# A change to a kernel

A Trainium2 kernel in raw Bass for eight cores. Each change is traced through the code before it is run; then its result is given, and at the end why.

## The inputs

From the reference program:

~~~python
kernel_name = 'mk_adj_resnorm_d1_adj_r2_7f86a3'
~~~

The reference program's inputs, by name, type and shape, before any split over the cores:

~~~text
x: float32 [4096, 128]
adj: float32 [4096, 4096]
L0_gnn_gat_W: float32 [3, 128, 128]
L0_gnn_gat_a: float32 [3, 256, 1]
L0_gnn_edge_Wih: float32 [384, 128]
L0_gnn_edge_Whh: float32 [384, 128]
L0_gnn_edge_bih: float32 [384]
L0_gnn_edge_bhh: float32 [384]
L0_gnn_node_Wih: float32 [384, 128]
L0_gnn_node_Whh: float32 [384, 128]
L0_gnn_node_bih: float32 [384]
L0_gnn_node_bhh: float32 [384]
~~~

## The kernel

This version passes the check below. Parts that the changes do not touch are left out, as marked.

~~~python
import numpy as np
from contextlib import ExitStack
import concourse.bass as bass
import concourse.mybir as mybir
from concourse.alu_op_type import AluOpType as ALU
CORES = 8
P = 128
N = 4096
T = N // P
R = N // CORES
RT = R // P
HEADS = 3
G3 = 3 * P
ALPHA = 0.2
NEG_INF = -9.0e15
EPS = 1e-5
DC = 3
CC = 3
NC = DC + CC * RT
UT = DC + CC
GN = 10
GX = GN - RT
CLASSES = 1 + RT
FIRST = CLASSES
TABD = P + R
TABC = P + P
PIECES = 4
PB = T // PIECES
PJ = PB * P
HB = T // 2
RC = CLASSES * HB
QB = 8
QUARTERS = T // QB
PARTS = 3
EC = HEADS * PARTS
EK = EC + PARTS
ECN = EC + PARTS
BIG = 3.0e38
CPACK = 4 * P + 2 * RC + T + 5 + G3 + 2 * HEADS + 12 + T
RB = 5
MR = 4
SKIP = 2 * N
# ... lines 43 to 46 left out
ACT = mybir.ActivationFunctionType
AX = mybir.AxisListType
def build(nc, d, out):
    ctx = ExitStack()
    with ctx:
        def sb(name, shape, dt=fp32):
            return ctx.enter_context(nc.sbuf_tensor(name, shape, dt))
        def sem(name):
            return ctx.enter_context(nc.semaphore(name))
        e_dram = nc.dram_tensor("e_rows", (2 * HEADS, N), fp32, kind="Internal").ap()
# ... lines 57 to 59 left out
        def within(pack, first, size, parts=0):
            x = pack[:, first:first + size]
            return x.rearrange("p (a b) -> p a b", a=parts) if parts else x
# ... lines 63 to 66 left out
        WT = within(cpack, C0 + T + 5, G3, HEADS)
# ... lines 68 to 72 left out
        W = within(lpack, 0, G3, HEADS)
# ... lines 74 to 77 left out
        identb = sb("identb", [P, P], bf16)
# ... lines 79 to 87 left out
        XH = sb("XH", [P, 2, R])
# ... lines 89 to 113 left out
        BIASD = sb("BIASD", [P, DC, R], bf16)
        BIASC = sb("BIASC", [P, CC * RT, P], bf16)
# ... lines 116 to 148 left out
        def at(start, size):
            return arena[:, start:start + size]
        def at16(start, size):
            return arena[:, start:start + size // 2].bitcast(bf16)
# ... lines 153 to 157 left out
        EARLY = 5 * N + MR * (QB * P // 2)
# ... lines 159 to 164 left out
        TAB = 7 * N + N // 2
        tabd = at(TAB, DC * TABD).rearrange("p (c f) -> p c f", f=TABD)
        tabc = at(TAB + DC * TABD, RT * CC * TABC).rearrange("p (c f) -> p c f", f=TABC)
        SC = [at(2 * N + k * R, R) for k in range(6)]
        SE = [at(2 * N + (11 + k) * R, R) for k in (0, 1, 2, 3, 0, 0)]
        gsum, yc, yo, EN, SN = (at(2 * N + (6 + k) * R, R) for k in range(5))
        yc, yo = (y.rearrange("p (t f) -> p t f", f=P) for y in (yc, yo))
        ST = at(6 * N, R)
        NS = at(6 * N + 2 * R, HEADS * R).rearrange("p (h i) -> p h i", h=HEADS)
# ... lines 174 to 182 left out
        psum = ctx.enter_context(nc.psum_tensor("psum", [P, 8, 512], fp32))
        bank = [psum[:, i, :] for i in range(8)]
        b16 = lambda i: bank[i].bitcast(bf16)
        EB, MISC, TB, NSB = 2, 3, (4, 5, 6), 7
        ARG = (5, 6)
        COUNT, RANK, TOTAL, PB7 = 4, 5, 6, 7
        list_of = (bank[MISC][:, 0:2 * FIRST], bank[PB7][:, 0:2 * (NC - FIRST)])
        self_of = (bank[PB7][:, 64:64 + FIRST * EC], bank[PB7][:, 128:128 + (NC - FIRST) * EC])
        COLS = (slice(0, FIRST), slice(FIRST, NC))
# ... lines 192 to 197 left out
        s_diag, s_neg, s_cnt, s_cls, s_tot, s_totb, s_rank, s_ranked, s_offmm, s_off, s_lval, s_onehot, s_list, s_idx = map(sem, (
            "s_diag", "s_neg", "s_cnt", "s_cls", "s_tot", "s_totb", "s_rank", "s_ranked", "s_offmm", "s_off", "s_lval", "s_onehot", "s_list", "s_idx"))
        s_u, s_ue, s_hn, s_xh, s_p6, s_p6e, s_psplit, s_memp, s_self, s_selfr, s_bconst = map(sem, (
            "s_u", "s_ue", "s_hn", "s_xh", "s_p6", "s_p6e", "s_psplit", "s_memp", "s_self", "s_selfr", "s_bconst"))
# ... lines 202 to 208 left out
        FIN = ("egates", "etanh", "ez", "eb", "epre", "en", "enew", "ngates", "ntanh", "nz", "nb", "npre", "nn", "nnew",
# ... lines 210 to 215 left out
        CH = [(None, 0), *((t, 0) for t in range(RT)), (None, 1), (None, 2), *((t, q) for t in range(RT) for q in range(1, CC))]
# ... lines 217 to 219 left out
        DENSE = [c for c in range(NC) if dense(c)]
# ... lines 221 to 223 left out
        def tab_of(c):
            return tabd[:, CH[c][1], :] if dense(c) else tabc[:, own_of(c), :]
        def tabx(c):
            return tab_of(c)[:, 0:P]
        def adj_of(c):
            return tab_of(c)[:, P:P + R] if dense(c) else tab_of(c)[:, P:2 * P]
        def own_cols(c):
            return iota[:, :, :].rearrange("p t i -> p (t i)") if dense(c) else iota[:, tile_of(c), :]
        def bias_all(c):
            return BIASD[:, CH[c][1], :] if dense(c) else BIASC[:, own_of(c), :]
        def bias_of(c, t):
            return BIASD[:, CH[c][1], t * P:(t + 1) * P] if dense(c) else BIASC[:, own_of(c), :]
        def adj_tile(c, t):
            return tab_of(c)[:, P + t * P:P + (t + 1) * P] if dense(c) else tab_of(c)[:, P:2 * P]
        def on_act(c, q):
            return q % 2 == 1
        def evictions(c, q):
            own = on_act(c, q)
            return s_eva if own else s_evd, sum(on_act(*divmod(k, QUARTERS)) == own for k in range(QUARTERS * c + q + 1))
        GROUPS = [*((t, 0, [DENSE[0], first_of(t)]) for t in range(RT)),
                  (2, 1, DENSE[1:]), (3, 1, DENSE[1:]),
# ... lines 245 to 249 left out
        MISC_OF = {2: 0, 3: 1, 4: 2, 5: 3, 7: 4, 8: 5, 9: 6, 11: 7, 13: 8, NC: 9}
        UNITS = [(i, t, u, c) for i, (t, k, chunks) in enumerate(GROUPS) for u, c in enumerate(chunks)]
# ... lines 252 to 256 left out
        end_of = lambda i: sum(size_of(k) for k in range(i + 1))
        accs = lambda n: sum(not starts(k) for k in range(n + 1))
        arg_bank = lambda n: bank[ARG[n % 2]][:, 0:G3]
        SLOT = {}
        for n_, at_ in enumerate([(4, 1), (4, 2), (5, 1), (5, 2), (6, 1), (6, 2), (7, 2), (7, 3), (9, 1), (9, 2), (10, 1), (10, 2),
                                  (11, 1), (11, 2), (12, 1), (12, 2), (13, 1), (13, 2), (14, 1), (14, 2)]):
            SLOT[at_] = n_
        TAIL = len(SLOT)
        FIRST_OUT = {(5, 1): 0, (6, 1): 1, (7, 1): 2, (8, 2): 3}
        SCALED = {9: 4, 10: 5, 12: 6, 14: 7}
        FINISHED = {10: 4, 11: 5, 13: 6}
        DIVIDED = {14: 0}
        EVENTS = [("a", 4), ("a", 5), ("a", 6), ("n", 0), ("a", 7), ("a", 8), ("n", 1), ("a", 9), ("n", 2), ("n", 3)]
        event = lambda kind, t: EVENTS.index((kind, t)) + 1
        LATE = EVENTS.index(("a", GN - 2))
        SPREAD = [TB[0]] * LATE + [EB, TB[0], EB, EB, ARG[0]]
        spread_bank = lambda kind, t: by_head(bank[SPREAD[event(kind, t) - 1]][:, 0:G3])
        NBC, NSET = 7 + RT, 8 + HEADS
        ALL = slice(0, R)
        HALF = [slice(k * R // 2, (k + 1) * R // 2) for k in range(2)]
        HT = RT // 2
        EDGE_BANKS = (0, 1, 0)
        SUM_BANK = (4, 3)
        NODE_BANKS = ((0, 1, SUM_BANK[0]), (6, 2, SUM_BANK[1]))
        part_of = lambda b, i: bank[b][:, 0:i.stop - i.start]
        def gate_x(b, k, j, i):
            return nc.tensor.matmul(part_of(b, i), Wh[:, k, j * P:(j + 1) * P], ownT[:, i], start=True, stop=False)
        def gate_in(b, k, j, src, i, first=False):
            return nc.tensor.matmul(part_of(b, i), Wi[:, k, j * P:(j + 1) * P], src[:, i], start=first, stop=True)
        def reset_act(act, k, s, pre, banks, i, n):
            S = SC if k else SE
            act.wait_ge(s[pre + "gates"], 3 * n + 1)
            nc.scalar.activation(S[0][:, i], part_of(banks[0], i), ACT.Tanh, scale=0.5, bias=gb[:, k, 0:1]).then_inc(s[pre + "tanh"], 1)
        def update_act(act, k, s, pre, banks, i, n):
            S = SC if k else SE
            act.wait_ge(s[pre + "gates"], 3 * n + 2)
            nc.scalar.activation(S[1][:, i], part_of(banks[1], i), ACT.Tanh, scale=0.5, bias=gb[:, k, 1:2]).then_inc(s[pre + "z"], 1)
            act.wait_ge(s[pre + "z"], n + 1)
            nc.scalar.activation(S[2][:, i], S[1][:, i], ACT.Identity, scale=-0.5, bias=half[:, 0:1]).then_inc(s[pre + "b"], 1)
        def gates_act(act, k, s, pre, banks, i, n):
            reset_act(act, k, s, pre, banks, i, n)
            update_act(act, k, s, pre, banks, i, n)
        def cand_act(act, k, s, pre, i, n):
            S = SC if k else SE
            act.wait_ge(s[pre + "pre"], n + 1)
            nc.scalar.activation(S[5][:, i], S[4][:, i], ACT.Tanh, bias=gb[:, k, 2:3]).then_inc(s[pre + "n"], 1)
        def cand_dve(dve, link, k, s, pre, banks, i, n):
            S = SC if k else SE
            dve.wait_ge(s[pre + "tanh"], n + 1)
            nc.vector.scalar_tensor_tensor(S[4][:, i], S[0][:, i], 1.0, XH[:, k, i], ALU.add, ALU.mult)
            dve.wait_ge(s[pre + "z"], n + 1)
            link(nc.vector.scalar_tensor_tensor(S[3][:, i], S[1][:, i], 1.0, ownT[:, i], ALU.add, ALU.mult))
            dve.wait_ge(s[pre + "gates"], 3 * n + 3)
            nc.vector.tensor_tensor(S[4][:, i], S[4][:, i], part_of(banks[2], i), ALU.add).then_inc(s[pre + "pre"], 1)
        def new_dve(dve, link, s, pre, dest, i, n):
            S = SC if pre == "n" else SE
            dve.wait_ge(s[pre + "n"], n + 1)
            dve.wait_ge(s[pre + "b"], n + 1)
            link(nc.vector.tensor_tensor(S[4][:, i], S[5][:, i], S[2][:, i], ALU.mult))
            nc.vector.scalar_tensor_tensor(dest[:, i], S[3][:, i], 0.5 if pre == "e" else 1.0, S[4][:, i], ALU.mult, ALU.add).then_inc(s[pre + "new"], 1)
        def edge_gate(s, j):
            b = EDGE_BANKS[j]
            if j < 2:
                gate_x(b, 0, j, ALL)
            gate_in(b, 0, j, ST, ALL, first=(j == 2)).then_inc(s["egates"], 1)
        def heads_sum(t):
            k, q = divmod(t, HT)
            for h in range(HEADS):
                last = nc.tensor.matmul(bank[SUM_BANK[k]][:, q * P:(q + 1) * P], W[:, h, :], NS[:, h, t * P:(t + 1) * P], start=(h == 0), stop=(h == HEADS - 1))
            return last
        def node_x(k):
            r, z, _ = NODE_BANKS[k]
            gate_x(r, 1, 0, HALF[k])
            gate_x(z, 1, 1, HALF[k])
        def node_in(pe, s, k):
            r, z, cand = NODE_BANKS[k]
            pe.wait_ge(s["sn"], k + 1)
            gate_in(r, 1, 0, SN, HALF[k]).then_inc(s["ngates"], 1)
            gate_in(z, 1, 1, SN, HALF[k]).then_inc(s["ngates"], 1)
            gate_in(cand, 1, 2, SN, HALF[k], first=True).then_inc(s["ngates"], 1)
        def node_gates(pe, s, k):
            node_x(k)
            node_in(pe, s, k)
        def result_rows(pe, s, k):
            pe.wait_ge(s["nnew"], k + 1)
            for q in range(HT):
                t = HT * k + q
                last = nc.tensor.transpose(bank[SUM_BANK[k]][:, q * P:(q + 1) * P], gsum[:, t * P:(t + 1) * P], ident[:, :])
            last.then_inc(s["tr"], 1)
        def node_in_act(act, s, k):
            act.wait_ge(s["wsum"], k + 1)
            nc.scalar.activation(SN[:, HALF[k]], part_of(SUM_BANK[k], HALF[k]), ACT.Copy, scale=1.0 / HEADS).then_inc(s["sn"], 1)
        def node_act(act, s, k):
            gates_act(act, 1, s, "n", NODE_BANKS[k], HALF[k], k)
        def deviation(act, s, k):
            act.wait_ge(s["y"], k + 1)
            nc.scalar.activation(rstd[:, HT * k:HT * (k + 1)], mv[:, HT * k:HT * (k + 1), 1], ACT.Sqrt, bias=eps[:, 0:1]).then_inc(s["sq"], 1)
        def node_cand(dve, link, s, k):
            cand_dve(dve, link, 1, s, "n", NODE_BANKS[k], HALF[k], k)
        def node_new(dve, link, s, k):
            dve.wait_ge(s["enew"], 1)
            nc.vector.scalar_tensor_tensor(SC[3][:, HALF[k]], SC[3][:, HALF[k]], 0.5, EN[:, HALF[k]], ALU.mult, ALU.add)
            new_dve(dve, link, s, "n", gsum, HALF[k], k)
        def moments(dve, link, s, k):
            dve.wait_ge(s["tr"], k + 1)
            mine = range(HT * k, HT * (k + 1))
            for t in mine:
                last = nc.vector.scalar_tensor_tensor(yc[:, t, :], bank[SUM_BANK[k]][:, (t - HT * k) * P:(t - HT * k + 1) * P], owndiag[:, t:t + 1], ownx[:, t, :], ALU.mult, ALU.add)
            link(last)
            for t in mine:
                last = nc.vector.bn_stats(st6[:, t, :], yc[:, t, :])
            link(last)
            for t in mine:
                last = nc.vector.bn_aggr(mv[:, t, :], st6[:, t, :])
            last.then_inc(s["y"], 1)
        def normalize(dve, link, s, k):
            dve.wait_ge(s["sq"], k + 1)
            link(nc.vector.reciprocal(rstd[:, HT * k:HT * (k + 1)], rstd[:, HT * k:HT * (k + 1)]))
            for t in range(HT * k, HT * (k + 1)):
                last = nc.vector.tensor_scalar(yo[:, t, :], yc[:, t, :], mv[:, t, 0:1], rstd[:, t:t + 1], ALU.subtract, ALU.mult)
            last.then_inc(s["norm"], 1)
        def store(sp, s):
            rows_ = out.rearrange("(t p) f -> p t f", p=P)
            for k in range(2):
                sp.wait_ge(s["norm"], k + 1)
                sp.dma_start(rows_[:, HT * k:HT * (k + 1), :], yo[:, HT * k:HT * (k + 1), :]).then_inc(s["out"], 16)
            sp.wait_ge(s["out"], 32)
        def rest(eng, run):
            eng.wait_ge(s_flag, 1)
            found = eng.value_load(flag[0:1, 0:1], min_val=0, max_val=1)
            eng.wait_ge(f["out"], 32)
            with eng.If(found > 0):
                run()
        @block.sync
        def _(sp):
            sp.dma_start(cpack[:, :], d["cpack"]).then_inc(s_const, 16)
            own = d["adj"][0:R, :].rearrange("(t p) j -> p t j", p=P)
            def piece(s):
                sp.dma_start(prow[s], own[:, :, s * PJ:(s + 1) * PJ]).then_inc(piece_in[s], 16)
            def features(k):
                sp.dma_start(xT[:, k * N // 2:(k + 1) * N // 2], d["xT"][:, k * N // 2:(k + 1) * N // 2]).then_inc(xT_in[k], 16)
# ... lines 398 to 408 left out
            def general():
# ... lines 410 to 420 left out
                for t in range(RT):
# ... lines 422 to 424 left out
                    for h in range(HEADS):
                        if t or h:
                            sp.wait_ge(g["att"], t * HEADS + h)
                        sp.dma_start(gEp, e_dram[h:h + 1, :].to_broadcast([P, N])).then_inc(g["ep"], 16)
                        sp.dma_start(gEm, e_dram[HEADS + h:HEADS + h + 1, :].to_broadcast([P, N])).then_inc(g["ep"], 16)
                store(sp, gf)
            rest(sp, general)
        @block.gpsimd
        def _(pool):
# ... lines 434 to 454 left out
            def gather_tab(c):
                if c >= RB:
                    pool.wait_ge(s_bias, c - RB + 1)
                src = d["tab"] if dense(c) else d[f"tab{tile_of(c)}"]
                pool.indirect_dma_start(tab_of(c), None, src, bass.IndirectOffsetOnAxis(gidx[:, c:c + 1], axis=0),
                                        bounds_check=last, oob_is_err=False).then_inc(tab_in[c % RB], 16)
            def gather_rows(c):
                if c >= RB:
                    pool.wait_ge(s_tr, QUARTERS * (c - RB + 1))
                    pool.wait_ge(s_nrow, 2 * (c - RB + 1))
                elif c:
                    pool.wait_ge(s_cnt, c)
                    pool.wait_ge(s_neg, c)
                pool.indirect_dma_start(crow(c), None, d["adj"], bass.IndirectOffsetOnAxis(gidx[:, c:c + 1], axis=0),
                                        bounds_check=last, oob_is_err=False).then_inc(adj_in[c % RB], 16)
            pool.wait_ge(s_zero, 2)
            pool.wait_ge(s_idx, 2)
            for c in range(NC):
                if c == FIRST:
                    pool.wait_ge(s_idx, 4)
                gather_tab(c)
                gather_rows(c)
        @block.vector
        def _(dve):
            count = [0]
            def link(ins):
                ins.then_inc(dve_done, 1)
                count[0] += 1
                dve.wait_ge(dve_done, count[0])
            def mark(ins):
                ins.then_inc(dve_done, 1)
                count[0] += 1
                return count[0]
            dve.wait_ge(s_const, 16)
            nc.vector.tensor_copy(identb[:, :], ident).then_inc(s_bconst, 1)
            nc.vector.tensor_copy(trib[:, :], tri).then_inc(s_bconst, 1)
            nc.vector.tensor_copy(lowb[:, :], low).then_inc(s_bconst, 1)
            nc.vector.tensor_copy(selhb[:, :, :], selc[0:EK, :].unsqueeze(2).to_broadcast([EK, HEADS, P])).then_inc(s_bconst, 1)
            nc.vector.tensor_copy(hib[:, :], hival).then_inc(s_bconst, 1)
            nc.vector.tensor_scalar(loops[:, :], diagT, 0.0, None, ALU.is_gt).then_inc(s_bconst, 1)
            for t in range(RT):
                nc.vector.tensor_scalar(iota[:, t, :], lanes0, float(t * P), None, ALU.add).then_inc(s_bconst, 1)
            nc.vector.tensor_copy(iota_sb, lanes0.unsqueeze(2).to_broadcast([P, P, HB])).then_inc(s_bconst, 1)
            dve.wait_ge(piece_in[0], 16)
            for t in range(RT):
# ... lines 500 to 502 left out
            def classes(j):
                dve.wait_ge(s_cnt, 2 * (j + 1))
                link(nc.vector.tensor_scalar(need4[:, j, :, :].rearrange("p b t -> p (b t)"), bank[COUNT][:, j * HB * RT:(j + 1) * HB * RT], 0.0, None, ALU.is_gt))
                link(nc.vector.tensor_reduce(tiles[:, j, :], need4[:, j, :, :], AX.X, ALU.add))
                m = mark(nc.vector.tensor_scalar(single[:, j, :], tiles[:, j, :], 1.0, None, ALU.is_equal))
                nc.vector.tensor_scalar(cls[:, j, 0, :], tiles[:, j, :], 1.0, None, ALU.is_gt).then_inc(s_cls, 1)
                dve.wait_ge(dve_done, m)
                nc.vector.tensor_tensor(cls[:, j, 1:CLASSES, :], need4[:, j, :, :].rearrange("p b t -> p t b"),
                                        single[:, j, :].unsqueeze(1).to_broadcast([P, RT, HB]), ALU.mult).then_inc(s_cls, 1)
            def total(j):
                dve.wait_ge(s_tot, j + 1)
                nc.vector.tensor_copy(totals[0:RC, j:j + 1], bank[TOTAL][0:RC, j:j + 1]).then_inc(s_totb, 1)
            def members(into, val, j, parts):
                flat = into.rearrange("p k q b -> p (k q) b")
                wide = [P, CLASSES, parts.stop - parts.start, HB]
                link(nc.vector.tensor_tensor(into, cls[:, j, :, :].unsqueeze(2).to_broadcast(wide), part_q[:, parts, j, :].unsqueeze(1).to_broadcast(wide), ALU.mult))
                nc.vector.tensor_tensor(val[:, 0, :, :], flat, hib[:, j * HB:(j + 1) * HB].unsqueeze(1).to_broadcast([P, flat.shape[1], HB]), ALU.mult).then_inc(s_lval, 1)
                nc.vector.tensor_scalar(val[:, 1, :, :], flat, lane, None, ALU.mult).then_inc(s_lval, 1)
            def members2(j):
                members(member2[:, j, :, :, :], listval2[:, j, :, :, :], j, slice(1, CC))
            def ranked(j):
                dve.wait_ge(s_rank, j + 1)
                link(nc.vector.tensor_tensor(ranks[:, :, :], bank[RANK][:, j * RC:(j + 1) * RC].rearrange("p (k b) -> p k b", b=HB), cls[:, j, :, :], ALU.mult))
                nc.vector.tensor_reduce(rank[:, j, :], ranks[:, :, :].rearrange("p k b -> p b k"), AX.X, ALU.add).then_inc(s_ranked, 1)
                dve.wait_ge(s_ranked, j + 1)
                nc.vector.tensor_scalar(turn[:, 0, :], rank[:, j, :], float(P), None, ALU.is_ge)
                nc.vector.tensor_scalar(part_q[:, 0, j, :], rank[:, j, :], float(P), None, ALU.is_lt)
                nc.vector.tensor_scalar(part_q[:, 2, j, :], rank[:, j, :], 2.0 * P, None, ALU.is_ge)
                link(nc.vector.tensor_scalar(turn[:, 1, :], rank[:, j, :], 2.0 * P, None, ALU.is_ge))
                nc.vector.tensor_tensor(part_q[:, 1, j, :], turn[:, 0, :], turn[:, 1, :], ALU.subtract)
                link(nc.vector.scalar_tensor_tensor(slot[:, :], turn[:, 0, :], -float(P), rank[:, j, :], ALU.mult, ALU.add))
                m = mark(nc.vector.scalar_tensor_tensor(slotb[:, :], turn[:, 1, :], -float(P), slot[:, :], ALU.mult, ALU.add))
                if j == 0:
                    members(member1[:, :, :].unsqueeze(2), listval1[:, :, :, :], 0, slice(0, 1))
                dve.wait_ge(dve_done, m)
                hb = HB // 2
                for k in range(2):
                    mine = slice(k * hb, (k + 1) * hb)
                    nc.vector.tensor_tensor(onehot[:, :, j * HB + k * hb:j * HB + (k + 1) * hb], iota_sb[:, :, mine],
                                            slotb[:, mine].unsqueeze(1).to_broadcast([P, P, hb]), ALU.is_equal).then_inc(s_onehot, 1)
            def numbered(j):
                n = COLS[j].stop - COLS[j].start
                dve.wait_ge(s_list, j + 1)
                block_, lane_ = list_of[j][:, 0:n], lanes[:, COLS[j]]
                link(nc.vector.tensor_copy(lane_, list_of[j][:, n:2 * n]))
                nc.vector.scalar_tensor_tensor(gidx[:, COLS[j]], block_, float(SKIP), lane_, ALU.add, ALU.add).then_inc(s_idx, 1)
                nc.vector.scalar_tensor_tensor(selfidx[:, COLS[j]], block_, selfoff, lane_, ALU.add, ALU.add).then_inc(s_idx, 1)
            def own_projections(j):
                if j == 0:
                    wide = [P, HB, FIRST, EC]
                    nc.vector.tensor_tensor(memP1, member1[:, :, :].rearrange("p k b -> p b k").unsqueeze(3).to_broadcast(wide),
                                            own9[:, 0:HB, :].unsqueeze(2).to_broadcast(wide), ALU.mult).then_inc(s_memp, 1)
                else:
                    wide = [P, HB, NC - FIRST, EC]
                    for k in range(2):
                        last = nc.vector.tensor_tensor(memP2[:, k * HB:(k + 1) * HB], member2[:, k, :, :, :].rearrange("p k q b -> p b (k q)").unsqueeze(3).to_broadcast(wide),
                                                       own9[:, k * HB:(k + 1) * HB, :].unsqueeze(2).to_broadcast(wide), ALU.mult)
                    last.then_inc(s_memp, 1)
            def own_read(j):
                dve.wait_ge(s_self, j + 1)
                nc.vector.tensor_reduce(selfP[:, COLS[j], :], self_of[j].rearrange("p (c h v) -> p c h v", h=HEADS, v=PARTS), AX.X, ALU.add).then_inc(s_selfr, 1)
            def split3(parts, val, rest_, done):
                link(nc.vector.tensor_copy(parts[0], val))
                link(nc.vector.tensor_tensor(rest_, val, parts[0], ALU.subtract))
                link(nc.vector.tensor_copy(parts[1], rest_))
                nc.vector.tensor_tensor(parts[2], rest_, parts[1], ALU.subtract).then_inc(done, 1)
            dve.wait_ge(s_set, NSET)
            dve.wait_ge(s_bconst, NBC)
            classes(0)
            total(0)
            ranked(0)
            numbered(0)
            dve.wait_ge(s_offmm, 1)
            nc.vector.tensor_scalar(off1[:, :], bank[TOTAL][:, 8:8 + RC], float(P), None, ALU.max).then_inc(s_off, 1)
            members2(0)
            dve.wait_ge(s_p6, 2)
            nc.vector.tensor_copy(P6[:, :, :].rearrange("p t k -> p (t k)"), bank[PB7][:, 0:T * 2 * HEADS]).then_inc(s_p6e, 1)
            dve.wait_ge(s_p6e, 1)
            heads9 = P9[:, :, 0:EC].rearrange("p t (h v) -> p t h v", v=PARTS)
            split3([heads9[:, :, :, v] for v in range(PARTS)], P6[:, :, 0:HEADS], Prest[:, :, 0:HEADS], s_psplit)
            dve.wait_ge(s_psplit, 1)
            link(nc.vector.tensor_tensor(own9[:, :, :], P9[:, :, 0:EC], loops[:, :].unsqueeze(2).to_broadcast([P, T, EC]), ALU.mult))
            own_projections(0)
            def prepare(c):
                dve.wait_ge(tab_in[c % RB], 16 * (c // RB + 1))
                if c == 0:
                    dve.wait_ge(s_idx, 2)
                if c == FIRST:
                    dve.wait_ge(s_idx, 4)
                return mark(nc.vector.scalar_tensor_tensor(adj_of(c), own_cols(c), selfidx[:, c:c + 1], adj_of(c), ALU.not_equal, ALU.mult))
            def bias(c, prepared):
                dve.wait_ge(dve_done, prepared)
                nc.vector.tensor_scalar(bias_all(c), adj_of(c), 0.0, NEG_INF, ALU.is_equal, ALU.mult).then_inc(s_bias, 1)
            def evict(c, q):
                n = QUARTERS * c + q
                dve.wait_ge(s_tr, n + 1)
                if n >= MR:
                    dve.wait_ge(s_e, n - MR + 1)
                nc.vector.tensor_scalar(maskT[n % MR].rearrange("p b s -> p (b s)"), b16(n % 2), BIG, 1.0, ALU.mult, ALU.min).then_inc(s_evd, 1)
            def linear(c):
                dve.wait_ge(s_e, QUARTERS * (c + 1))
                nc.vector.tensor_reduce(lin[:, c, :], bank[EB][:, 0:ECN].rearrange("p (h v) -> p h v", v=PARTS), AX.X, ALU.add).then_inc(s_eread, 1)
                dve.wait_ge(s_selfr, 1 if c < FIRST else 2)
                dve.wait_ge(s_bias, c + 1)
                dve.wait_ge(s_eread, c + 1)
                return mark(nc.vector.tensor_tensor(full[:, c, :], lin[:, c, 0:HEADS], selfP[:, c, :], ALU.subtract))
            def leaky(c, prev):
                dve.wait_ge(dve_done, prev)
                return mark(nc.vector.scalar_tensor_tensor(e[:, c, :], full[:, c, :], ALPHA, full[:, c, :], ALU.mult, ALU.max))
            def part(c, v, prev):
                dve.wait_ge(dve_done, prev)
                into = esplit[:, c % 2, 0:EC].rearrange("p (h v) -> p h v", v=PARTS)
                if v == 0:
                    if c >= 2:
                        dve.wait_ge(s_misc, c - 1)
                    return mark(nc.vector.tensor_copy(into[:, :, 0], e[:, c, :]))
                if v == 1:
                    return mark(nc.vector.tensor_copy(into[:, :, 1], erest[:, c % 2, :]))
                nc.vector.tensor_tensor(into[:, :, 2], erest[:, c % 2, :], into[:, :, 1], ALU.subtract).then_inc(s_esp, 1)
            def left(c, prev):
                dve.wait_ge(dve_done, prev)
                return mark(nc.vector.tensor_tensor(erest[:, c % 2, :], e[:, c, :], esplit[:, c % 2, 0:EC].rearrange("p (h v) -> p h v", v=PARTS)[:, :, 0], ALU.subtract))
            def chunk_max(c):
                dve.wait_ge(s_t, c + 1)
                if dense(c):
                    nc.vector.tensor_reduce(cmax[:, :, :, column(0, c)].rearrange("p t h -> p h t"),
                                            psum[:, TB[0]:TB[-1] + 1, :].rearrange("p h (t s) -> p h t s", s=P), AX.X, ALU.max).then_inc(s_max, 1)
                else:
                    nc.vector.tensor_reduce(cmax[:, tile_of(c), :, column(tile_of(c), c)], bank[TB[0]][:, 0:G3].rearrange("p (h s) -> p h s", s=P), AX.X, ALU.max).then_inc(s_max, 1)
            def group_max(i):
                t, k, chunks = GROUPS[i]
                dve.wait_ge(s_max, chunks[-1] + 1)
                link(nc.vector.tensor_reduce(mraw[:, i, :], cmax[:, t, :, 0:width(i)], AX.X, ALU.max))
                link(nc.vector.tensor_scalar(mneg[:, i, :], mraw[:, i, :], NEG_INF / 2, -1.0, ALU.max, ALU.mult))
                if k:
                    nc.vector.tensor_tensor(mdif[:, i - RT, :], mneg[:, i, :], mneg[:, group(t, k - 1), :], ALU.subtract).then_inc(s_dif, 1)
                if i >= 2:
                    dve.wait_ge(s_misc, 1 + [m for m in MISC_OF if MISC_OF[m] == i - 2][0])
                split3([msplit[:, i % 2, :, EC + v] for v in range(PARTS)], mneg[:, i, :], mrest[:, i, :], s_msp)
            def weigh(n):
                i, t, u, c = UNITS[n]
                dve.wait_ge(s_p, n + 1)
                if n >= 2:
                    dve.wait_ge(s_num, n - 1)
                nc.vector.tensor_tensor(wgt[n % 2], pex[n % 4], adj_tile(c, t).unsqueeze(1).to_broadcast([P, HEADS, P]), ALU.mult).then_inc(s_w, 1)
                if u == 1:
                    if i >= 2:
                        dve.wait_ge(s_den, i - 1)
                    nc.vector.tensor_tensor(acc[i % 2], pex[(n - 1) % 4], pex[n % 4], ALU.add).then_inc(s_acc, 1)
                elif u:
                    dve.wait_ge(s_acc, accs(n - 1))
                    nc.vector.tensor_tensor(acc[i % 2], acc[i % 2], pex[n % 4], ALU.add).then_inc(s_acc, 1)
            def mine(t):
                return NS[:, :, t * P:(t + 1) * P]
            def scaled(i):
                t, k, _ = GROUPS[i]
                dve.wait_ge(s_alpha, i - RT + 1)
                dve.wait_ge(s_dread, t + 1)
                dve.wait_ge(s_raw, group(t, k - 1) + 1)
                nc.vector.tensor_tensor(den1[:, t, :], den1[:, t, :], alpha[:, i - RT, :], ALU.mult)
                dve.wait_ge(s_spread, event("a", i))
                nc.vector.tensor_tensor(mine(t), mine(t), spread_bank("a", i), ALU.mult).then_inc(s_norm, 1)
            def finished(i):
                t = GROUPS[i][0]
                dve.wait_ge(s_norm, event("a", i))
                dve.wait_ge(s_den, i + 1)
                if not is_final(i):
                    link(nc.vector.tensor_tensor(den1[:, t, :], bank[NSB][:, G3:G3 + HEADS], den1[:, t, :], ALU.add))
                    nc.vector.tensor_tensor(mine(t), mine(t), by_head(bank[NSB][:, 0:G3]), ALU.add).then_inc(s_raw, 1)
                    return
                link(nc.vector.tensor_tensor(den[:, t, :], bank[NSB][:, G3:G3 + HEADS], den1[:, t, :], ALU.add))
                link(nc.vector.tensor_scalar(den[:, t, :], den[:, t, :], 1e-30, None, ALU.max))
                nc.vector.reciprocal(rden[:, t, :], den[:, t, :]).then_inc(s_rcp, 1)
                nc.vector.tensor_tensor(mine(t), mine(t), by_head(bank[NSB][:, 0:G3]), ALU.add).then_inc(s_raw, 1)
            def divided(t):
                dve.wait_ge(s_raw, final_of(t) + 1)
                dve.wait_ge(s_spread, event("n", t))
                nc.vector.tensor_tensor(mine(t), mine(t), spread_bank("n", t), ALU.mult).then_inc(s_norm, 1)
            bias(0, prepare(0))
            for c in range(NC):
# ... lines 683 to 690 left out
                    m = linear(c - 1)
                if c - 1 in MISC_OF:
                    group_max(MISC_OF[c - 1])
                if c:
                    m = leaky(c - 1, m)
                if c < NC - 1:
                    prepared = prepare(c + 1)
                if c:
                    m = part(c - 1, 0, m)
                    m = left(c - 1, m)
                if c < NC - 1:
                    bias(c + 1, prepared)
                if c:
                    m = part(c - 1, 1, m)
                    part(c - 1, 2, m)
                if c in FINISHED:
                    finished(FINISHED[c])
                if c == 1:
                    ranked(1)
                if (c, 1) in SLOT:
                    weigh(SLOT[c, 1])
                evict(c, 2)
                if c in DIVIDED:
                    divided(DIVIDED[c])
                if (c, 2) in SLOT:
                    weigh(SLOT[c, 2])
                if c in SCALED:
                    scaled(SCALED[c])
                if c == 0:
                    classes(1)
                    total(1)
                if c == 1:
                    members2(1)
                if c == 2:
                    numbered(1)
                    own_projections(1)
                if c == 3:
                    own_read(1)
            c = NC - 1
            chunk_max(c - 1)
            m = linear(c)
            m = leaky(c, m)
            m = part(c, 0, m)
            m = left(c, m)
            m = part(c, 1, m)
            part(c, 2, m)
            finished(GN - 3)
            weigh(TAIL)
            weigh(TAIL + 1)
            chunk_max(c)
            group_max(GN - 1)
            scaled(GN - 2)
            finished(GN - 2)
# ... lines 744 to 771 left out
            def general():
# ... lines 773 to 783 left out
                def scores_of(t):
                    dve.wait_ge(g["e"], QUARTERS * (t + 1))
                    link(nc.vector.tensor_reduce(lin6[:, :], bank[EB][:, 0:18].rearrange("p (k v) -> p k v", v=3), AX.X, ALU.add))
                    nc.vector.scalar_tensor_tensor(E6[:, t, :], lin6[:, :], ALPHA, lin6[:, :], ALU.mult, ALU.max).then_inc(g["edone"], 1)
                def off_diagonal(t):
                    dve.wait_ge(g[f"in{t % 2}"], 16 * (t // 2 + 1))
                    blk = gR[t % 2][:, t * P:(t + 1) * P]
                    nc.vector.tensor_tensor(blk, blk, off[:, :], ALU.mult).then_inc(g["off"], 1)
# ... lines 792 to 804 left out
                for t in range(RT):
# ... lines 806 to 808 left out
                    for h in range(HEADS):
# ... lines 810 to 818 left out
                        link(nc.vector.tensor_tensor(gB, gB, gC, ALU.add))
                        nc.vector.tensor_reduce(gmx[:, 1:2], gB, AX.X, ALU.max, negate=True).then_inc(g["mx"], 1)
                        dve.wait_ge(g["ex"], i + 1)
                        link(nc.vector.reciprocal(gmx[:, 3:4], gmx[:, 2:3]))
# ... lines 823 to 835 left out
            def negative(s):
                act.wait_ge(piece_in[s], 16)
                if s == 0:
                    act.wait_ge(s_diag, 1)
                if s >= 1:
                    act.wait_ge(s_neg, s)
                if s == PIECES - 1:
                    act.wait_ge(s_nrow, 2)
                nc.scalar.activation(at16(7 * N, N), rows[s], ACT.Relu, scale=-1.0, accum_out=negown[:, s:s + 1]).then_inc(s_neg, 1)
# ... lines 845 to 849 left out
            def check(c, q):
                i = 2 * c + q // 2
                act.wait_ge(adj_in[c % RB], 16 * (c // RB + 1))
                if i >= 2:
                    act.wait_ge(s_nrow, i - 1)
                act.wait_ge(s_neg, PIECES - 1 if c == 0 else PIECES)
                nc.scalar.activation(dump[i % 2], crow(c)[:, q * QB * P:(q + 1) * QB * P], ACT.Relu, scale=-1.0, accum_out=negrow[:, i:i + 1]).then_inc(s_nrow, 1)
            def evict(c, q):
                n = QUARTERS * c + q
                act.wait_ge(s_tr, n + 1)
                if n >= MR:
                    act.wait_ge(s_e, n - MR + 1)
                nc.scalar.activation(maskT[n % MR].rearrange("p b s -> p (b s)"), b16(n % 2), ACT.Sign).then_inc(s_eva, 1)
            def score_row(c):
                act.wait_ge(s_misc, c + 1)
                nc.scalar.activation(erow[:, c, :], b16(MISC)[0:EK, 0:P], ACT.Copy).then_inc(s_erow, 1)
            def max_row(m):
                i = MISC_OF[m]
                act.wait_ge(s_misc, m + 1)
                if i >= 2:
                    act.wait_ge(s_arg, end_of(i - 2))
                nc.scalar.activation(mrow[:, i % 2, :, :].rearrange("p h i -> p (h i)"), b16(MISC)[0:EK, P:P + G3], ACT.Copy).then_inc(s_mrow, 1)
            def exps(n):
                act.wait_ge(s_arg, n + 1)
                if n >= 4:
                    act.wait_ge(s_acc, accs(n - 4 + starts(n - 4)))
                nc.scalar.activation(pex[n % 4].rearrange("p h i -> p (h i)"), arg_bank(n), ACT.Exp).then_inc(s_p, 1)
            def support_out(t):
                act.wait_ge(s_sup, t + 1)
                nc.scalar.activation(ST[:, t * P:(t + 1) * P], bank[MISC][:, 2 * P:3 * P], ACT.Copy).then_inc(s_st, 1)
            def first_out(t):
                act.wait_ge(s_den, t + 1)
                nc.scalar.activation(den1[:, t, :], bank[NSB][:, G3:G3 + HEADS], ACT.Copy).then_inc(s_dread, 1)
                nc.scalar.activation(NS[:, :, t * P:(t + 1) * P], by_head(bank[NSB][:, 0:G3]), ACT.Copy).then_inc(s_raw, 1)
            def rescale(i):
                act.wait_ge(s_dif, i - RT + 1)
                nc.scalar.activation(alpha[:, i - RT, :], mdif[:, i - RT, :], ACT.Exp).then_inc(s_alpha, 1)
            def hidden(k):
                act.wait_ge(s_gb, 7)
                act.wait_ge(s_hn, k + 1)
                nc.scalar.activation(XH[:, k, :], bank[ARG[k]], ACT.Identity, scale=0.5, bias=gb[:, k, 3:4]).then_inc(s_xh, 1)
# ... lines 891 to 946 left out
                def gathered(n, dst):
                    for q in range(8):
                        act.wait_ge(g["agtr"], 8 * n + q + 1)
                        if q == 0 and n:
                            act.wait_ge(g["ag"], n)
                        nc.scalar.activation(gW[:, q * 512:(q + 1) * 512], bank[q % 2], ACT.Copy).then_inc(g["agev"], 1)
                    act.wait_ge(g["ag"], n + 1)
                    nc.scalar.activation(dst, bank[EB][:, 0:P], ACT.Copy).then_inc(g["agout"], 1)
# ... lines 955 to 970 left out
        def _(pe):
            def counts(s):
                pe.wait_ge(piece_in[s], 16)
                for b in range(PB):
                    for t in range(RT):
                        i = (s * PB + b) * RT + t
                        last = nc.tensor.matmul(bank[COUNT][:, i:i + 1], high(rows[s][:, t * PJ + b * P:t * PJ + (b + 1) * P]), onesb[:, :], start=True, stop=True)
                last.then_inc(s_cnt, 1)
            def projections(k):
                pe.wait_ge(s_ue, 1)
                pe.wait_ge(xT_in[k], 16)
                for b in range(k * HB, (k + 1) * HB):
                    done = nc.tensor.matmul(bank[PB7][:, b * 2 * HEADS:(b + 1) * 2 * HEADS], xT[:, b * P:(b + 1) * P], U6[:, :], start=True, stop=True)
                done.then_inc(s_p6, 1)
            flat = lambda x: x.rearrange("p k b -> p (k b)")
            def total(j):
                pe.wait_ge(s_cls, 2 * (j + 1))
                if j:
                    pe.wait_ge(s_off, 1)
                nc.tensor.matmul(bank[TOTAL][0:RC, j:j + 1], flat(cls[:, j, :, :]), onesb[:, :], start=True, stop=True).then_inc(s_tot, 1)
            def place(j):
                into = bank[RANK][:, j * RC:(j + 1) * RC]
                if j:
                    nc.tensor.matmul(into, ident, off1[:, :], start=True, stop=False)
                nc.tensor.matmul(into, trib[:, :], flat(cls[:, j, :, :]), start=(j == 0), stop=False)
                pe.wait_ge(s_totb, j + 1)
                nc.tensor.matmul(into, totals[0:RC, j:j + 1].to_broadcast([RC, P]), lowb[0:RC, 0:RC], start=False, stop=True).then_inc(s_rank, 1)
            def first_size():
                nc.tensor.matmul(bank[TOTAL][:, 8:8 + RC], totals[0:RC, 0:1].to_broadcast([RC, P]), lowb[0:RC, RC:2 * RC], start=True, stop=True).then_inc(s_offmm, 1)
            def numbers(j):
                pe.wait_ge(s_lval, 2 if j == 0 else 6)
                if j:
                    pe.wait_ge(s_selfr, 1)
                for b in range((j + 1) * HB):
                    if b % (HB // 2) == 0:
                        pe.wait_ge(s_onehot, 1 + b // (HB // 2))
                    val = listval1[:, :, :, b] if j == 0 else listval2[:, b // HB, :, :, b % HB]
                    last = nc.tensor.matmul(list_of[j], onehot[:, :, b], val.rearrange("p v c -> p (v c)"), start=(b == 0), stop=(b == (j + 1) * HB - 1))
                last.then_inc(s_list, 1)
            def own_projections(j):
                pe.wait_ge(s_memp, j + 1)
                if j:
                    pe.wait_ge(s_idx, 4)
                for b in range((j + 1) * HB):
                    val = (memP2 if j else memP1)[:, b, :, :]
                    last = nc.tensor.matmul(self_of[j], onehot[:, :, b], val.rearrange("p c k -> p (c k)"), start=(b == 0), stop=(b == (j + 1) * HB - 1))
                last.then_inc(s_self, 1)
            def hidden(k):
                pe.wait_ge(s_hx, 16)
                pe.wait_ge(s_max, 1)
                nc.tensor.matmul(bank[ARG[k]], Wh[:, k, 2 * P:], ownT, start=True, stop=True).then_inc(s_hn, 1)
            pe.wait_ge(s_set, NSET)
            pe.wait_ge(s_const, 16)
            for h in range(HEADS):
                for k in range(2):
                    last = nc.tensor.matmul(bank[0][:, 3 * k + h:3 * k + h + 1], WT[:, h, :], a12[:, 3 * k + h:3 * k + h + 1], start=True, stop=True)
            last.then_inc(s_u, 1)
            pe.wait_ge(s_diag, 1)
            counts(0)
            counts(1)
            pe.wait_ge(s_bconst, NBC)
            total(0)
            place(0)
            first_size()
            numbers(0)
            projections(0)
            projections(1)
            counts(2)
            own_projections(0)
            def evicted(c, q):
                pe.wait_ge(*evictions(c, q))
            def transpose(c, q):
                n = QUARTERS * c + q
                if q == 0:
                    pe.wait_ge(adj_in[c % RB], 16 * (c // RB + 1))
                if n == 0:
                    pe.wait_ge(s_ue, 1)
                if n >= 2:
                    evicted(*divmod(n - 2, QUARTERS))
                for b in range(QB):
                    k = q * QB + b
                    last = nc.tensor.transpose(b16(n % 2)[:, b * P:(b + 1) * P], high(crow(c)[:, k * P:(k + 1) * P]), identb[:, :])
                last.then_inc(s_tr, 1)
            def sums(c, q):
                if q == 0 and c:
                    pe.wait_ge(s_eread, c)
                evicted(c, q)
                for b in range(QB):
                    last = nc.tensor.matmul(bank[EB][:, 0:ECN], maskT[(QUARTERS * c + q) % MR][:, b, :], P9[:, q * QB + b, :], start=(q == 0 and b == 0), stop=(q == QUARTERS - 1 and b == QB - 1))
                last.then_inc(s_e, 1)
            rows_done, maxes_done, supports_done, spreads_done, biased_done, args_done, dense_done = ([0] for _ in range(7))
            def misc_free():
                if rows_done[0]:
                    pe.wait_ge(s_erow, rows_done[0])
                if maxes_done[0]:
                    pe.wait_ge(s_mrow, maxes_done[0])
                if supports_done[0]:
                    pe.wait_ge(s_st, supports_done[0])
            def misc(c):
# ... lines 1070 to 1074 left out
                if c == 0:
                    pe.wait_ge(s_idx, 2)
                if c < NC:
                    last = nc.tensor.transpose(b16(MISC)[0:EK, 0:P], esplit[:, c % 2, :], identb[:, :])
                    rows_done[0] += 1
                if c in MISC_OF:
                    for h in range(HEADS):
                        last = nc.tensor.transpose(b16(MISC)[0:EK, (1 + h) * P:(2 + h) * P], msplit[:, MISC_OF[c] % 2, h, :], identb[:, :])
                    maxes_done[0] += 1
                last.then_inc(s_misc, 1)
# ... lines 1085 to 1109 left out
            def args(n):
                i, t, u, c = UNITS[n]
                if u == 0:
                    pe.wait_ge(s_mrow, i + 1)
                if n >= 2:
                    pe.wait_ge(s_p, n - 1)
                else:
                    pe.wait_ge(s_xh, n + 1)
                pe.wait_ge(s_max, dense_done[0])
                args_done[0] = n + 1
                nc.tensor.matmul(by_head(arg_bank(n)), identb[:, :], bias_of(c, t).unsqueeze(1).to_broadcast([P, HEADS, P]), start=True, stop=False)
                nc.tensor.matmul(arg_bank(n), erow[:, c, :], mrow[:, i % 2, :, :].rearrange("p h i -> p (h i)"), start=False, stop=True).then_inc(s_arg, 1)
            def support(t):
                chunks = [*DENSE, first_of(t), *late_of(t)]
                pe.wait_ge(s_bias, last_of(t) + 1)
                misc_free()
                for c in chunks:
                    last = nc.tensor.matmul(bank[MISC][:, 2 * P:3 * P], tabx(c), adj_tile(c, t), start=(c == chunks[0]), stop=(c == chunks[-1]))
                last.then_inc(s_sup, 1)
                supports_done[0] += 1
            def weighted(n):
                i, t, u, c = UNITS[n]
                pe.wait_ge(s_w, n + 1)
                if u == 0:
                    pe.wait_ge(s_raw, i) if i else pe.wait_ge(s_selfr, 2)
                nc.tensor.matmul(bank[NSB][:, 0:G3], tabx(c), wgt[n % 2].rearrange("p h i -> p (h i)"), start=(u == 0), stop=ends(n)).then_inc(s_num, 1)
                if ends(n):
                    pe.wait_ge(s_acc, accs(n))
                    for h in range(HEADS):
                        last = nc.tensor.matmul(bank[NSB][:, G3 + h:G3 + h + 1], acc[i % 2][:, h, :], ones[:, 0:1], start=True, stop=True)
                    last.then_inc(s_den, 1)
            def spread(kind, t):
# ... lines 1142 to 1162 left out
                into = spread_bank(kind, t)
                by = alpha[:, t - RT, :] if kind == "a" else rden[:, t, :]
                for h in range(HEADS):
                    last = nc.tensor.matmul(into[:, h, :], by[:, h:h + 1].to_broadcast([P, P]), ident, start=True, stop=True)
                last.then_inc(s_spread, 1)
                spreads_done[0] += 1
            pe.wait_ge(s_psplit, 1)
            for c in range(NC):
                transpose(c, 0)
                if c:
                    sums(c - 1, 2)
                if c >= 2:
                    biased(c - 2)
                if (c - 1, 2) in SLOT:
                    weighted(SLOT[c - 1, 2])
                transpose(c, 1)
                if c:
                    sums(c - 1, 3)
                if c == 1:
                    place(1)
                if (c, 1) in SLOT:
                    args(SLOT[c, 1])
                if (c - 1, 3) in SLOT:
                    weighted(SLOT[c - 1, 3])
                if c in DIVIDED:
                    spread("n", DIVIDED[c])
                for t in range(RT):
                    if last_of(t) == c:
                        support(t)
                if c == 3:
                    own_projections(1)
                transpose(c, 2)
                sums(c, 0)
                if (c, 2) in SLOT:
                    args(SLOT[c, 2])
                if c in SCALED:
                    spread("a", SCALED[c])
                transpose(c, 3)
                sums(c, 1)
                if c:
                    misc(c - 1)
                if (c, 3) in SLOT:
                    args(SLOT[c, 3])
                if (c, 1) in SLOT:
                    weighted(SLOT[c, 1])
                if c == 1:
                    numbers(1)
                if c == 0:
                    counts(3)
                    total(1)
                if c == 3:
                    hidden(0)
                    hidden(1)
            c = NC - 1
            sums(c, 2)
            biased(c - 1)
            sums(c, 3)
            args(TAIL)
            args(TAIL + 1)
            weighted(TAIL - 1)
            misc(c)
            spread("a", GN - 2)
            biased(c)
            weighted(TAIL)
            weighted(TAIL + 1)
            misc(c + 1)
            spread("n", 1)
            args(TAIL + 2)
            args(TAIL + 3)
# ... lines 1232 to 1256 left out
            pe.wait_ge(s_chk, 1)
            nc.tensor.matmul(bank[NSB][0:1, 0:1], ones[:, 0:1], chk[:, 3:4], start=True, stop=True).then_inc(s_chkmm, 1)
            result_rows(pe, f, 1)
            def general():
# ... lines 1261 to 1317 left out
def kernel(x, adj, L0_gnn_gat_W, L0_gnn_gat_a, L0_gnn_edge_Wih, L0_gnn_edge_Whh, L0_gnn_edge_bih, L0_gnn_edge_bhh,
# ... lines 1319 to 1327 left out
    iota = np.tile(np.arange(N, dtype=f32), (P, 1))
# ... lines 1329 to 1331 left out
    consts = (1 - np.eye(P), np.eye(P), np.triu(np.ones((P, P)), 1), np.tile(lane, (P, 1)),
# ... lines 1333 to 1337 left out
    for core in range(CORES):
# ... lines 1339 to 1341 left out
        per_core.append({
# ... lines 1343 to 1345 left out
            "cpack": wide(*consts, np.tile((np.arange(T) * P - SKIP).astype(f32), (P, 1)), lane, np.full(P, SKIP), heads_of, *weights, diag.reshape(T, P).T),
# ... lines 1347 to 1351 left out
    d = {k: nc.dram_tensor("in_" + k, v.shape, mybir.dt.from_np(v.dtype), kind="ExternalInput").ap() for k, v in per_core[0].items()}
    out = nc.dram_tensor("out", (R, P), fp32, kind="ExternalOutput").ap()
# ... lines 1354 to 1357 left out
~~~

## The check

Each version is built for the chip and then run in the instruction-level simulator with its race detector on. The run must end, and the outputs must be finite and agree with the reference within bounds. A version can fail by a data race, a semaphore race, a deadlock, NaN or inf, wrong values, a read of memory that it has not written, or a refusal by the build. The simulator fills memory that was never written with NaN and refuses most reads of bytes that still belong to an earlier tile.

## Change 1, to the kernel above

~~~diff
--- before.py
+++ after.py
@@ -272,6 +272,7 @@
         SPREAD = [TB[0]] * LATE + [EB, TB[0], EB, EB, ARG[0]]
         spread_bank = lambda kind, t: by_head(bank[SPREAD[event(kind, t) - 1]][:, 0:G3])
         NBC, NSET = 7 + RT, 8 + HEADS
+        BUSY = {1: (8, 2), 2: (6, 4)}
         ALL = slice(0, R)
         HALF = [slice(k * R // 2, (k + 1) * R // 2) for k in range(2)]
         HT = RT // 2
@@ -534,6 +535,8 @@
                 m = mark(nc.vector.scalar_tensor_tensor(slotb[:, :], turn[:, 1, :], -float(P), slot[:, :], ALU.mult, ALU.add))
                 if j == 0:
                     members(member1[:, :, :].unsqueeze(2), listval1[:, :, :, :], 0, slice(0, 1))
+                return m
+            def onehots(j, m):
                 dve.wait_ge(dve_done, m)
                 hb = HB // 2
                 for k in range(2):
@@ -570,7 +573,8 @@
             dve.wait_ge(s_bconst, NBC)
             classes(0)
             total(0)
-            ranked(0)
+            m = ranked(0)
+            onehots(0, m)
             numbered(0)
             dve.wait_ge(s_offmm, 1)
             nc.vector.tensor_scalar(off1[:, :], bank[TOTAL][:, 8:8 + RC], float(P), None, ALU.max).then_inc(s_off, 1)
@@ -706,7 +710,9 @@
                 if c in FINISHED:
                     finished(FINISHED[c])
                 if c == 1:
-                    ranked(1)
+                    placed = ranked(1)
+                if c == 2:
+                    numbered(1)
                 if (c, 1) in SLOT:
                     weigh(SLOT[c, 1])
                 evict(c, 2)
@@ -720,9 +726,9 @@
                     classes(1)
                     total(1)
                 if c == 1:
+                    onehots(1, placed)
                     members2(1)
                 if c == 2:
-                    numbered(1)
                     own_projections(1)
                 if c == 3:
                     own_read(1)
@@ -1037,6 +1043,10 @@
             projections(1)
             counts(2)
             own_projections(0)
+            def keep_busy(count):
+                for k in range(count):
+                    nc.tensor.matmul(bank[PB7][:, 2 * P:4 * P].rearrange("p (k i) -> p k i", i=P), identb[:, :],
+                                     identb[:, :].unsqueeze(1).to_broadcast([P, 2, P]), start=True, stop=True)
             def evicted(c, q):
                 pe.wait_ge(*evictions(c, q))
             def transpose(c, q):
@@ -1178,8 +1188,8 @@
                 transpose(c, 1)
                 if c:
                     sums(c - 1, 3)
-                if c == 1:
-                    place(1)
+                if c == 2:
+                    numbers(1)
                 if (c, 1) in SLOT:
                     args(SLOT[c, 1])
                 if (c - 1, 3) in SLOT:
@@ -1205,11 +1215,18 @@
                     args(SLOT[c, 3])
                 if (c, 1) in SLOT:
                     weighted(SLOT[c, 1])
-                if c == 1:
-                    numbers(1)
                 if c == 0:
+                    pe.wait_ge(s_selfr, 1)
+                    keep_busy(16)
                     counts(3)
+                    keep_busy(5)
                     total(1)
+                    keep_busy(4)
+                    place(1)
+                    keep_busy(4)
+                if c in BUSY:
+                    pe.wait_ge(s_idx, BUSY[c][1])
+                    keep_busy(BUSY[c][0])
                 if c == 3:
                     hidden(0)
                     hidden(1)
~~~

### Trace

1. Hunks in order.
   - `BUSY = {1: (8, 2), 2: (6, 4)}` is new: a matmul count and an `s_idx` value for trips 1 and 2.
   - Vector: `ranked` now returns `m`, and its tail becomes `onehots(j, m)`. This touches `onehot`, `slotb`, `iota_sb`, `s_onehot` and `dve_done`.
   - Vector prologue: `m = ranked(0)` then `onehots(0, m)`.
   - Vector loop: `placed = ranked(1)` in trip 1. `numbered(1)` moves before `evict(2, 2)`. `onehots(1, placed)` follows `evict(1, 2)`. The old `numbered(1)` goes.
   - Tensor: `keep_busy(count)` writes `bank[PB7][:, 256:512]`.
   - Tensor loop: `place(1)` leaves trip 1 for the end of trip 0. `numbers(1)` moves from the end of trip 1 to after `sums(1, 3)` in trip 2. `keep_busy` goes into trips 0, 1 and 2, behind waits on `s_selfr` and `s_idx`.

2. Legality of `keep_busy`. The stationary operand is `identb` [128,128] bf16. The moving operand is `identb` broadcast to [128,2,128], 256 columns, both in SBUF. The output is 256 fp32 = 1024 bytes inside one 2 KiB bank. `identb` was written under `s_bconst`, and PE waited for `NBC` before `total(0)`. It is legal and initialised.

3. Columns of bank 7. NC = 3 + 3*4 = 15 and FIRST = 5.
   - `list_of[1]` is 0:20.
   - `self_of[0]` is 64:109.
   - `self_of[1]` is 128:218.
   - The projections use 0:192.
   - `keep_busy` uses 256:512, disjoint from all of these.
   - NSB is also 7, and `weighted` writes 0:384 with denominators from 384. The first SLOT key is (4, 1), so the first `weighted` comes in trip 4, after the last `keep_busy` in trip 2.

4. Does `start=True` break an open sum? The Trainium skill's PSUM page says that it clears the written bits of the whole bank on the quadrants touched, not the data. `numbers(1)` issues its 32 matmuls within one call, as does each `own_projections`. No `keep_busy` falls inside a group, and finished data stays. This closes.

5. Bank collision in trip 0. The same page says that two engines may not touch one bank and quadrant together, even at disjoint columns. Earlier Vector readers of bank 7 are the `P6` copy and `own_read(0)`. The copy precedes `s_p6e`, `s_psplit` and `s_memp`, and PE waited on the last two. `own_read(0)` increments `s_selfr`, and `pe.wait_ge(s_selfr, 1)` stands before the 16 matmuls. The five, four and four that follow meet no other bank 7 reader, since `list_of[1]` is read only in trip 2.

6. Can that new wait hang? The call `own_read(0)` lies in the omitted start of the Vector loop. It must precede `linear(0)` in trip 1, which waits for `s_selfr` 1. If it is in trip 0, its own wait, `s_self` 1, is met by PE before the loop, and all is well. If it is in trip 1, `classes(1)` in Vector's trip 0 would wait for `s_cnt` 4, which comes from `counts(3)`, now behind the new wait: a cycle. The printed lines do not decide the place, so this stays as a residual risk.

7. `place(1)` at the end of trip 0. PE `total(1)` waits for `s_cls` 4 and `s_off` 1, then raises `s_tot` to 2. Vector `total(1)`, last in its trip 0, copies and raises `s_totb` to 2. `place(1)` waits for exactly 2. The Vector trip-0 items before it need `s_tr` 3 from `transpose(0, 2)`, which PE has already issued. `off1` is covered by `s_off`. There is no cycle. Bank 5 is free: `ranked(0)` read it before `off1` was written.

8. `numbers(1)` formerly stood before `biased(0)` and held PE until `ranked(1)` had read bank 5. Does `biased(0)`, in trip 2 and concerning banks TB = (4, 5, 6), now overtake that read? Its body is partly omitted, but PE in trip 2 first runs `transpose(2, 0)`: n = 8 waits for `evictions(1, 2)`. That is `s_evd` at 4, from evicts (0,0), (0,2), (1,0), (1,2). Vector issues `evict(1, 2)` after `ranked(1)`, whose bank read is a `link` that Vector waits out. `classes(1)` (bank 4) likewise completed through its links. The `total(1)` copy out of bank 6 was awaited by `place(1)` through `s_totb`. All three banks are covered without the old position.

9. `onehots(1, placed)`. `placed` is the count marked by the `slotb` write. Between come `evict(1, 2)` and inactive branches, neither touching `dve_done`, so the wait asks for the current count. `slotb` has no later writer. For j = 0 the `members` link raises the count beyond `m` before the wait for `m`, which is harmless. Slices 16:32 of `onehot` are written, while `numbers(0)` and `own_projections(0)` read 0:16. The loop's own `m` is untouched, because the result goes to `placed`.

10. `numbers(1)` in trip 2 waits for `s_lval` 6 (2 + 2 + 2), `s_selfr` 1 and `s_onehot` up to 1 + 24/8 = 4. `onehots(1)` and `members2(1)` supply the last of these at the end of Vector's trip 1, which needs `s_rank` 2 from trip 0. Do later writes reach `listval2` before the delayed read? The arena layout is omitted, but the next Vector write in this setup chain, `memP2`, follows `numbered(1)`, which waits for `s_list` 2.

11. `numbered(1)` before `evict(2, 2)`: could Vector block PE? Earlier in Vector's trip 2, `linear(1)` needs `s_e` 8, from `sums(1, 3)`, directly before `numbers(1)` on PE. PE then has `numbers(1)`, for which it needs no trip-2 eviction that follows `numbered(1)`. `transpose(2, 2)`, n = 10, needs only `evict(2, 0)`; its position is in the omitted loop start. `sums(2, 2)`, the consumer of `evict(2, 2)`, is in trip 3. No cycle shows.

12. BUSY waits. Trip 1 asks for `s_idx` 2, given by `numbered(0)`. Its eight matmuls follow the read guarded in step 5. Trip 2 asks for `s_idx` 4, and `numbered(1)` gives the last two increments on its `gidx` and `selfidx` writes, both reading bank 7. All four increments are needed, and the copy before them is linked, so every bank 7 read has ended. `own_projections(1)` in trip 3 writes it next, and `own_read(1)` waits for `s_self` 2.

13. Middle and last use. In trip 4, `weighted(0)` waits for `s_selfr` 2, so `own_read(1)` is over. It starts columns 0:384 afresh, and the denominators start afresh too, so the filler values in 256:512 are never read. The last trips contain no new code.

14. Weighing. No fault follows from the printed code. The riskiest new access is the filler in bank 7 beside Vector reads, closed by `pe.wait_ge(s_selfr, 1)` and by `pe.wait_ge(s_idx, 4)` in trip 2. The lost protection of bank 5 is replaced by `evictions(1, 2)`. The unseen place of `own_read(0)` leaves a possible deadlock. The forecast is a pass.

Verdict before the run: it passes the check (chance of passing: 84 in 100).

### Result

The version passed the check. It also gave the right result on a Trainium2 chip.

## Why change 1 passed

A near version failed with a data race:

~~~text
PsumBankConflict: PSUM bank conflict (core 0): PE WRITE(psum) and the earlier DVE READ(psum) both use PSUM bank 7, partitions 0-31, and nothing orders them: the earlier instruction is DVE instruction #53 and engine PE is only synchronized with DVE instructions through #52.
Prior Instruction I-385 : DVE TensorReduce wait:S[s_self]>=1 out=[dt.float32@selfP_set:[[45, 128], [1, 15]]] in=[dt.float32@psum_set+3648:[[4096, 128], [3, 15], [1, 3]]] op=AluOpType.add axis=AxisListType.X  update:S[s_selfr]++1
[cut]
~~~

From that version to this one:

~~~diff
--- before.py
+++ after.py
@@ -273,5 +273,5 @@
         spread_bank = lambda kind, t: by_head(bank[SPREAD[event(kind, t) - 1]][:, 0:G3])
         NBC, NSET = 7 + RT, 8 + HEADS
-        BUSY = {1: 8, 2: 6, 3: 4}
+        BUSY = {1: (8, 2), 2: (6, 4)}
         ALL = slice(0, R)
         HALF = [slice(k * R // 2, (k + 1) * R // 2) for k in range(2)]
@@ -1217,4 +1217,5 @@
                     weighted(SLOT[c, 1])
                 if c == 0:
+                    pe.wait_ge(s_selfr, 1)
                     keep_busy(16)
                     counts(3)
@@ -1225,5 +1226,6 @@
                     keep_busy(4)
                 if c in BUSY:
-                    keep_busy(BUSY[c])
+                    pe.wait_ge(s_idx, BUSY[c][1])
+                    keep_busy(BUSY[c][0])
                 if c == 3:
                     hidden(0)
~~~

The riskiest place is the filler in trip 0. `keep_busy` has the tensor engine write `bank[PB7][:, 256:512]`, while `own_read(0)` has the vector engine reduce `self_of[0]`, columns 64:109 of the same bank. The columns are disjoint, but the Trainium skill's PSUM page forbids two engines in one bank and quadrant at once, and the message applies the same rule. So the read must be ordered before the write. `pe.wait_ge(s_selfr, 1)` does that, because `own_read(0)` increments `s_selfr` on the reduce itself.

The near version lacks that line. Its message names the reduce that waits for `s_self` 1, at element 3648 = 7*512 + 64, and updates `s_selfr`. The tensor engine is ordered only through vector instruction #52, and the reduce is #53. The writer is likely the first `keep_busy(16)` matmul, since the message does not print it.

In trip 2, `pe.wait_ge(s_idx, 4)` covers the reads of `list_of[1]` by `numbered(1)`, and the trip 3 filler, which stood ahead of any printed wait for `own_read(1)`, is gone. The near version lacked these edits too, but the part of its message that is printed reports no failure at those two places.

In the kernel before the change there was no filler. Its next bank 7 writer, `numbers(1)`, had its own `pe.wait_ge(s_selfr, 1)`.

The trace in hindsight. The forecast was right. Step 5 decided it: it found the shared bank despite disjoint columns and closed it with the `s_selfr` wait. Step 12 closed trips 1 and 2. Recounted: 109, 218, 192 and 20 in step 3, `s_evd` 4 in step 8, `s_lval` 6 and `s_onehot` 4 in step 10. Step 6 left the place of `own_read(0)` open because those loop lines are left out. The completed run rules out the cycle it described. Steps 8, 10 and 11 also touched left-out lines (the body of `biased`, the arena layout, the loop start), and the pass shows no fault there in the simulator.

To carry over. When filler matmuls are added to a PSUM bank that another engine still reads, check for each call that the tensor engine is ordered after the last such read, for example by a wait on that read's increment. Disjoint columns of the bank do not make it safe.
